# A change to a kernel

A Trainium2 kernel in raw Bass. Each change is traced through the code before it is run; then its result is given, and at the end why.

## The inputs

From the reference program:

~~~python
kernel_name = 'mk_gnn_resnorm_d1_gnn_r8_608c05'
~~~

The reference program's inputs, by name, type and shape:

~~~text
x: float32 [6250, 256]
src: int32 [200000]
dst: int32 [200000]
L0_gnn_W_gc: float32 [256, 256]
L0_gnn_b_gc: float32 [256]
L0_gnn_W_res: float32 [256, 256]
L0_gnn_b_res: float32 [256]
L0_gnn_Wg: float32 [256, 64]
L0_gnn_bg: float32 [64]
L0_gnn_w1: float32 [64, 256, 512]
L0_gnn_b1: float32 [64, 512]
L0_gnn_w2: float32 [64, 512, 256]
L0_gnn_b2: float32 [64, 256]
L0_gnn_gamma: float32 [256]
L0_gnn_beta: float32 [256]
~~~

## The kernel

This version passes the check below. Parts that the changes do not touch are left out, as marked.

~~~python
import concourse.bass as bass
from concourse import mybir
from contextlib import ExitStack
F32 = mybir.dt.float32
BF16 = mybir.dt.bfloat16
I32 = mybir.dt.int32
U32 = mybir.dt.uint32
I16 = mybir.dt.int16
ALU = mybir.AluOpType
ACT = mybir.ActivationFunctionType
AX = mybir.AxisListType
P = 128
N, D, EDGES = 6250, 256, 200000
H, EX, TOPK, CAP = 512, 64, 2, 1024
BN_EPS = LN_EPS = 1e-5
NT = -(-N // P)
LAST = N - (NT - 1) * P
NPAD = NT * P
EB = -(-EDGES // (P * P))
EFULL = EDGES // P
ETAIL = EDGES - EFULL * P
CPG = 8
COLS = EB * P
GCOLS = COLS // CPG
RING = 6
HOTS = 2
GROUPS = -(-EDGES // (P * CPG))
STEPS = -(-GROUPS // RING)
LASTQ = GROUPS - (STEPS - 1) * RING
HB = 32
HQ = 2
HSTEPS = -(-(-(-EDGES // P)) // (HQ * HB))
SLOTCH = CAP // P
SC = EX * SLOTCH
MAIN = 3
TG = 7
NB = NT // TG
PAD_SRC = NPAD - 1
PAD_DST = 50 * P
UNUSED = 1.0e6
POOL_SCALES = tuple(range(2, NB))
DVE_NORMS = 4
DK, HK = D // P, H // P
def graph_moe_kernel(nc, x, src, dst, W_gc, b_gc, W_res, b_res, Wg, bg, w1, b1, w2, b2, gamma, beta, out):
    ctx = ExitStack()
    with ctx:
        def sb(name, shape, dt=F32):
            return ctx.enter_context(nc.sbuf_tensor(name, shape, dt))
        def sem(name):
            return ctx.enter_context(nc.semaphore(name))
        table = nc.dram_tensor("table", (NPAD, D), F32, kind="Internal").ap()
        nodes = nc.dram_tensor("nodes", (NPAD, D), F32, kind="Internal").ap()
        y2 = nc.dram_tensor("y2", (TOPK * NPAD, D), F32, kind="Internal").ap()
        xs = sb("xs", [P, NT, D])
        acc = sb("acc", [P, NT, D + 1])
        ident = sb("ident", [P, P])
        ones = sb("ones", [P, P])
        ones_last = sb("ones_last", [P, P])
        pcol = sb("pcol", [P, 1])
        iota_f = sb("iota_f", [P, P])
        iota_b = sb("iota_b", [P, P], BF16)
# ... lines 62 to 69 left out
        acc_flat = acc[:, :, :].rearrange("p t d -> p (t d)")
        raw_src = acc_flat[:, 0:COLS].bitcast(I32).rearrange("p (b e) -> p b e", e=P)
        raw_dst = acc_flat[:, COLS:2 * COLS].bitcast(I32).rearrange("p (b e) -> p b e", e=P)
        loT = acc_flat[:, 2 * COLS:2 * COLS + COLS // 2].bitcast(BF16)
        hiT = acc_flat[:, 2 * COLS + COLS // 2:3 * COLS].bitcast(BF16)
        srcT = sb("srcT", [P, COLS])
        dstT = sb("dstT", [P, COLS])
        high0 = RING // 2 * CPG * (D + 1)
        stage = sb("stage", [P, high0 + CPG * P])
        ring_low = sb("ring", [P, RING // 2, CPG, D + 1])
        ring_high = stage[:, 0:high0].rearrange("p (q j r) -> p q j r", q=RING // 2, j=CPG)
        ring_idx = sb("ring_idx", [P, RING, CPG], I32)
        hot_low = sb("hot", [P, CPG, P])
        hot = (hot_low[:, :, :], stage[:, high0:high0 + CPG * P].rearrange("p (j d) -> p j d", j=CPG))
        slots = sb("slots", [P, 2, SC], I32)
        hotx = slots[:, :, :].rearrange("p a s -> p (a s)").bitcast(F32).rearrange("p (j d) -> p j d", j=CPG)
        dstx = sb("dstx", [P, CPG])
        dstq = sb("dstq", [P, HOTS, CPG])
        neg_tile = sb("neg_tile", [P, NT])
        neg_base = sb("neg_base", [P, GCOLS])
        mnmx = sb("mnmx", [P, 2, EB])
        rng_f = sb("rng_f", [EB, 2, P // CPG])
        rng_i = sb("rng_i", [EB, 2, P // CPG], I32)
        rng = sb("rng", [1, 2, GCOLS])
        code = sb("code", [1, GCOLS], I32)
        deg = sb("deg", [P, NT])
        rs = sb("rs", [P, NT])
# ... lines 97 to 138 left out
        def piece(n):
            taken_to[0] += n
            return arena[:, taken_to[0] - n:taken_to[0]]
# ... lines 142 to 151 left out
        mean, var, vroot, scale = xS, yS, tS[:, 0:DK, :].rearrange("p c r -> p (c r)"), tS[:, DK:2 * DK, :].rearrange("p c r -> p (c r)")
        slot_idx = sb("slot_idx", [P, 2, 2, MAIN], I32)
        xtra_idx = sb("xtra_idx", [P, 2], I32)
        stats = srcT[:, 0:TG * 6].rearrange("p (t s) -> p t s", s=6)
        mv = srcT[:, TG * 6:TG * 6 + 2 * NT].rearrange("p (t s) -> p t s", s=2)
        banks = [ctx.enter_context(nc.psum_tensor(f"bank{i}", [P, 512], F32)) for i in range(8)]
        lo_hot = stage[:, 0:HQ * HB * P // 2].bitcast(BF16).rearrange("p (b n c) -> p b n c", b=HQ, c=HB)
        hi0 = HQ * HB * P // 2
        hi_hot = stage[:, hi0:hi0 + HQ * HB * NT // 2].bitcast(BF16).rearrange("p (b t c) -> p b t c", b=HQ, c=HB)
        ring_flat = ring_low[:, :, :, :].rearrange("p a b c -> p (a b c)")
        iota_n = ring_flat[:, 0:P * HB // 2].bitcast(BF16).rearrange("p (n c) -> p n c", c=HB)
        s0 = 2 * TG * D
        SFX = 656
        sfx = stage[0:1, s0:s0 + 2 * SFX].rearrange("o (a g) -> o a g", a=2)
        code_f = stage[0:1, s0 + 2 * SFX:s0 + 2 * SFX + GCOLS]
        sfx_one = code[:, :].bitcast(F32)
        scaled = stage[:, 0:2 * TG * D].rearrange("p (b t d) -> p b t d", b=2, t=TG)
        ini = sem("ini")
        const_p = sem("const_p")
        const_d = sem("const_d")
        src_loaded, dst_loaded, x_loaded, w_loaded = sem("src_loaded"), sem("dst_loaded"), sem("x_loaded"), sem("w_loaded")
        srch_f, dst_f = sem("srch_f"), sem("dst_f")
        tr_done, tr_copied = sem("tr_done"), sem("tr_copied")
        hots_ready, hist_mm = sem("hots_ready"), sem("hist_mm")
        mm_tr, mm_red, mm_row, nb_done = sem("mm_tr"), sem("mm_red"), sem("mm_row"), sem("nb_done")
        deg_ready, deg_sqrt, rs_ready = sem("deg_ready"), sem("deg_sqrt"), sem("rs_ready")
        h_ready = sem("h_ready")
        table_buf = [sem("table_buf0"), sem("table_buf1")]
        acc_zero = sem("acc_zero")
        code_ready = sem("code_ready")
        idx_ready = sem("idx_ready")
# ... lines 183 to 215 left out
        def nth(e, par):
            return e // 2 if isinstance(e, int) else (e - par) // 2
        def landed(e, par):
            return nth(e, par) * 16 + 16
        def prior_scatter(e, par):
            return nth(e, par) * 16
        def out_bank(k):
            return banks[6 + k % 2][:, 0:D]
        def ring(q):
            return ring_low[:, q, :, :] if q < RING // 2 else ring_high[:, q - RING // 2, :, :]
        block = ctx.enter_context(nc.Block())
        T_BANKS = (4, 5, 6, 7)
        NTR = -(-EB // 4)
        LISTS = 3
        def group_code(eng, g):
            return eng.value_load(code[0:1, bass.ds(g, 1)], min_val=0, max_val=(1 << 24) - 1)
        def field(eng, c, k):
            return nc.s_assert_within(eng.snap((c >> (6 * k)) & 63), 0, NT if k > 1 else NT - 1,
                                      skip_runtime_bounds_check_because="the tables hold tiles below NT")
        def a_tile(t):
            return nc.s_assert_within(t, 0, NT - 1, skip_runtime_bounds_check_because="the codes hold tiles below NT")
        DEPTH = 3
        def ticks_of_group(eng, c, tick):
            before = field(eng, c, 2)
            now = field(eng, c, 3)
            with eng.If(now > before):
                i = a_tile(before)
                def behind(k, stage):
                    with eng.If(i > k - 1):
                        stage(nc.s_assert_within(i - k, 0, NT - 1 - k,
                                                 skip_runtime_bounds_check_because="the branch holds it above zero"))
                tick(i, behind)
# ... lines 248 to 252 left out
                    def behind(k, stage):
                        with eng.If(t > k - 1):
                            stage(nc.s_assert_within(t - k, 0, NT - 1 - k,
                                                     skip_runtime_bounds_check_because="the branch holds it above zero"))
                    tick(t, behind)
            for t in range(NT, NT + DEPTH):
                def behind(k, stage):
                    if t - k < NT:
                        stage(t - k)
                tick(None, behind)
        def inv_sqrt(dve, r, s, d):
            dve.reciprocal(r, s)
            dve.drain()
            dve.tensor_tensor(s, r, r, ALU.mult)
            dve.drain()
            dve.tensor_tensor(s, s, d, ALU.mult)
            dve.drain()
            dve.tensor_scalar(s, s, -0.5, 1.5, ALU.mult, ALU.add)
            dve.drain()
            dve.tensor_tensor(r, r, s, ALU.mult)
        @block.sync
        def _(sp):
            sp.wait_ge(ini, 1)
            for raw, edges, loaded in ((raw_src, src, src_loaded), (raw_dst, dst, dst_loaded)):
# ... lines 277 to 279 left out
                sp.dma_start(raw[0:r, nb, :], edges[nb * P * P:EFULL * P].rearrange("(r e) -> r e", e=P)).then_inc(loaded, 16)
                sp.dma_start(raw[r:r + 1, nb, 0:ETAIL], edges[EFULL * P:EDGES].rearrange("(r e) -> r e", r=1)).then_inc(loaded, 16)
            sp.dma_start(xs[:, 0:NT - 1, :], x[0:(NT - 1) * P, :].rearrange("(t p) d -> p t d", p=P)).then_inc(x_loaded, 16)
            sp.dma_start(xs[0:LAST, NT - 1, :], x[(NT - 1) * P:N, :]).then_inc(x_loaded, 16)
            sp.dma_start(wgc[:, :, :], W_gc.rearrange("(k p) n -> p k n", p=P)).then_inc(w_loaded, 16)
            sp.dma_start(wres[:, :, :], W_res.rearrange("(k p) n -> p k n", p=P)).then_inc(w_loaded, 16)
# ... lines 286 to 290 left out
            y2v = y2.rearrange("(p r) d -> p (r d)", p=P)
            with sp.Fori(0, TOPK * NPAD // P // 2) as i:
                sp.dma_start(y2v[:, bass.ds(i * (2 * D), 2 * D)], zeros[:, :]).then_inc(y2_zeroed, 16)
            sp.wait_ge(mm_red, 1)
            sp.dma_start(rng[0:1, 0, :], rng_f[:, 0, :]).then_inc(mm_row, 16)
            sp.dma_start(rng[0:1, 1, :], rng_f[:, 1, :]).then_inc(mm_row, 16)
            for g in range(NB):
                sp.wait_ge(h_ready, g + 1)
                tv = table[g * TG * P:(g + 1) * TG * P, :].rearrange("(t p) r -> p t r", p=P)
                sp.dma_start(tv, scaled[:, g % 2, :, :]).then_inc(table_buf[g % 2], 16)
            def weights(e, par, first):
                if not first:
                    for k in range(MAIN):
                        sp.wait_ge(l1_done[k], e - 1)
                sp.dma_start(w1s[:, par, :, :], w1[bass.ds(e, 1), :, :].rearrange("o (k p) h -> p (o k) h", p=P)).then_inc(w1_in[par], 16)
                if not first:
                    for k in range(MAIN):
                        sp.wait_ge(l2_done[k], e - 1)
                    sp.wait_ge(out_ready, MAIN * e - MAIN)
                sp.dma_start(w2s[:, par, :, :], w2[bass.ds(e, 1), :, :].rearrange("o (j p) d -> p (o j) d", p=P)).then_inc(w2_in[par], 16)
                sp.dma_start(b2s[:, par, :], b2[bass.ds(e, 1), :].rearrange("o d -> (o d)").partition_broadcast(P)).then_inc(b2_in[par], 16)
# ... lines 312 to 340 left out
            sp.dma_start(out[(NT - 1) * P:N, :], acc[0:LAST, NT - 1, 0:D]).then_inc(stored, 16)
            sp.wait_ge(stored, 16 * (NB + 1))
        @block.gpsimd
        def _(pool):
            pool.iota(iota_f[:, :], pattern=[[1, P]], base=0, channel_multiplier=0,
                      allow_small_or_imprecise_dtypes=True).then_inc(const_p, 1)
            pool.iota(iota_b[:, :], pattern=[[1, P]], base=0, channel_multiplier=0,
                      allow_small_or_imprecise_dtypes=True).then_inc(const_p, 1)
            pool.iota(pcol[:, :], pattern=[[0, 1]], base=0, channel_multiplier=1,
                      allow_small_or_imprecise_dtypes=True).then_inc(const_p, 1)
            pool.iota(iota_s[:, :], pattern=[[1, SC]], base=0, channel_multiplier=0,
                      allow_small_or_imprecise_dtypes=True).then_inc(const_p, 1)
            pool.iota(neg_tile[:, :], pattern=[[-P, NT]], base=0, channel_multiplier=0,
                      allow_small_or_imprecise_dtypes=True).then_inc(const_p, 1)
            pool.iota(hnum[:, :, :], pattern=[[NT, TOPK], [1, NT]], base=1, channel_multiplier=0,
                      allow_small_or_imprecise_dtypes=True).then_inc(const_p, 1)
            pool.memset(acc_flat[:, 3 * COLS:], 0.0).then_inc(acc_zero, 1)
            pool.iota(iota_n, pattern=[[1, P], [0, HB]], base=0, channel_multiplier=0,
                      allow_small_or_imprecise_dtypes=True).then_inc(const_p, 1)
            pool.wait_ge(rs_ready, 1)
            pool.memset(ring_low[:, :, :, D:D + 1], 1.0).then_inc(const_p, 1)
            pool.memset(acc_flat[:, 0:3 * COLS], 0.0).then_inc(acc_zero, 1)
            pool.wait_ge(const_p, 8)
            node_reg, row_reg = pool.alloc_register("last_node"), pool.alloc_register("last_row")
            pool.reg_mov(node_reg, N - 1)
            pool.reg_mov(row_reg, TOPK * NPAD - 1)
            last_node, last_row = node_reg, row_reg
            def start():
                pool.sem_inc(pool_starts, 1)
            for q in range(2):
                pool.wait_ge(table_buf[q], 16 * ((NB + 1 - q) // 2))
            def gather(it, first, final=False):
                for q in range(LASTQ if final else RING):
                    if first and q == RING // 2:
                        pool.wait_ge(code_ready, 1)
                        pool.memset(ring_high[:, :, :, D:D + 1], 1.0).then_inc(high_ones, 1)
                    pool.wait_ge(idx_ready, it * RING + (q + 1))
                    if not first:
                        pool.wait_ge(acc_added, it * RING + (q - RING + 1))
                    start()
                    for j in range(CPG):
                        pool.indirect_dma_start(
                            out=ring(q)[:, j, 0:D], out_offset=None, in_=table[:, :],
                            in_offset=bass.IndirectOffsetOnAxis(ap=ring_idx[:, q, j:j + 1], axis=0),
                            bounds_check=last_node, oob_is_err=False).then_inc(gath[q], 16)
# ... lines 386 to 396 left out
            def load_slots(e, par, first):
                if not first:
                    pool.wait_ge(tokens_t, e - 1)
                    start()
                pool.tensor_copy(slot_idx[:, par, 0, :], gidx[:, bass.ds(e * SLOTCH, MAIN)]).then_inc(slot_copied, 1)
                pool.wait_ge(slot_copied, e + 1)
                start()
                for k in range(MAIN):
                    pool.indirect_dma_start(
                        out=xg[:, par, k, :], out_offset=None, in_=nodes[:, :],
                        in_offset=bass.IndirectOffsetOnAxis(ap=slot_idx[:, par, 0, k:k + 1], axis=0),
                        bounds_check=last_node, oob_is_err=False).then_inc(gathered[par][k], 16)
# ... lines 409 to 448 left out
            def chunks_of(e):
                return pool.value_load(nch_i[0:1, bass.ds(e, 1)], min_val=1, max_val=SLOTCH)
            def expert(e, par, first, ahead=True):
                extra_chunks(e, chunks_of(e))
                if ahead:
                    load_slots(e + 2, par, False)
                store_slots(e, par, first)
# ... lines 456 to 471 left out
            for g in POOL_SCALES:
                yv = acc[:, g * TG:(g + 1) * TG, 0:D]
                pool.tensor_tensor(yv, yv, scale[:, :].unsqueeze(1).to_broadcast([P, TG, D]), ALU.mult).then_inc(pool_scaled, 1)
        @block.scalar
        def _(act):
            n = 0
            for which in range(LISTS):
                target = (loT, hiT, dstT)[which]
                for c in range(NTR):
# ... lines 481 to 483 left out
                    n += 1
            act.wait_ge(deg_ready, 1)
            act.activation(tmp[:, :], deg[:, :], ACT.Sqrt).then_inc(deg_sqrt, 1)
            act.sem_inc(nd_stored, 16)
            act.sem_inc(nd_yst, 1)
            act.wait_ge(b1_t, 1)
            act.activation(b1T[:, :, :], banks[3][:, 0:HK * EX], ACT.Copy)
            act.drain()
            act.wait_ge(code_ready, 1)
            def indices(it, q, first):
                if not first:
                    act.wait_ge(gath[q], it * (16 * CPG))
                act.activation(ring_idx[:, q, :], srcT[:, bass.ds((it * RING + q) * CPG, CPG)], ACT.Copy).then_inc(idx_ready, 1)
            def tick(i, behind):
                if i is not None:
                    act.wait_ge(nd_deg, i + 1)
                    act.activation(mS[:, :], acc[:, bass.ds(i, 1), 0:D], ACT.Copy)
                    act.activation(xS[:, :], xs[:, bass.ds(i, 1), :], ACT.Copy).then_inc(nd_in, 1)
                    act.activation(tmp[:, bass.ds(i, 1)], deg[:, bass.ds(i, 1)], ACT.Sqrt).then_inc(nd_sqrt, 1)
                def transposed_y(t):
                    act.wait_ge(nd_ytr, t + 1)
                    act.activation(ytS[:, :, :], banks[5][:, 0:D], ACT.Copy).then_inc(nd_yt, 1)
# ... lines 506 to 509 left out
                def keep_y(t):
                    act.wait_ge(nd_y, t + 1)
                    act.dma_start(nodes[bass.ds(t * P, P), :], yS[:, :]).then_inc(nd_stored, 16)
                    act.activation(acc[:, bass.ds(t, 1), 0:D], yS[:, :], ACT.Copy).then_inc(nd_yst, 1)
                behind(1, keep_y)
                if i is not None:
# ... lines 516 to 522 left out
                    act.drain()
                    act.activation(r, s, ACT.Identity, scale=r).then_inc(nd_root, 1)
            LEAD = RING
            for q in range(LEAD):
                indices(0, q, True)
            def step(it, first):
                for q in range(RING):
                    ahead = q + LEAD
                    indices(it + ahead // RING, ahead % RING, first and ahead < RING)
                    ticks_of_group(act, group_code(act, it * RING + q), tick)
# ... lines 533 to 557 left out
                def hidden(k):
                    for j in range(HK):
                        last = act.activation(h1[:, k, j, :], banks[2 + k][:, j * P:(j + 1) * P], ACT.Gelu,
                                              bias=b1e[:, j:j + 1])
                    last.then_inc(h1_ready[k], 1)
# ... lines 563 to 584 left out
            def normalise(g):
                act.wait_ge(roots_ready, g + 1)
                for t in range(TG if g < NB - 1 else TG - DVE_NORMS):
                    tile = g * TG + t
                    last = act.activation(acc[:, tile, 0:D], acc[:, tile, 0:D], ACT.Identity, bias=deg[:, tile:tile + 1],
                                          scale=rs[:, tile:tile + 1])
                last.then_inc(normed, 1)
            for g in range(NB):
                act.wait_ge(lnvar_ready, g + 1)
                act.activation(tmp[:, g * TG:(g + 1) * TG], deg[:, g * TG:(g + 1) * TG], ACT.Sqrt).then_inc(lnvar_sqrt, 1)
                if g:
                    normalise(g - 1)
            normalise(NB - 1)
        @block.vector
        def _(dve):
# ... lines 600 to 607 left out
            dve.memset(valid[:, :], 1.0)
            dve.wait_ge(const_p, 6)
            dve.tensor_scalar(ident[:, :], iota_f[:, :], pcol[:, 0:1], None, ALU.is_equal)
            dve.tensor_scalar(tri[:, :], iota_f[:, :], pcol[:, 0:1], None, ALU.is_gt)
            dve.drain()
            dve.tensor_scalar(valid[:, NT - 1:NT], pcol[:, :], float(LAST), None, ALU.is_lt)
            dve.drain()
# ... lines 615 to 617 left out
            dve.wait_ge(src_loaded, 48)
            s_lo, s_hi = stage[:, 0:COLS].bitcast(I32), stage[:, COLS:2 * COLS].bitcast(I32)
            flat = raw_src[:, :, :].rearrange("p b e -> p (b e)")
            dve.tensor_scalar(s_lo, flat, P - 1, None, ALU.bitwise_and)
            dve.drain()
            dve.tensor_copy(stage[:, 2 * COLS:3 * COLS], s_lo).then_inc(srch_f, 1)
            dve.tensor_scalar(s_hi, flat, 7, None, ALU.arith_shift_right)
            dve.drain()
            dve.tensor_copy(stage[:, 3 * COLS:4 * COLS], s_hi).then_inc(srch_f, 1)
            dve.wait_ge(dst_loaded, 48)
            dstf = srcT[:, :]
            dve.tensor_copy(dstf, raw_dst[:, :, :].rearrange("p b e -> p (b e)")).then_inc(dst_f, 1)
            dve.drain()
            dv = dstf.rearrange("p (b e) -> p b e", e=P)
            dve.tensor_reduce(mnmx[:, 0, :], dv, op=ALU.min, axis=AX.X)
            dve.tensor_reduce(mnmx[:, 1, :], dv, op=ALU.max, axis=AX.X).then_inc(dst_f, 1)
            dve.wait_ge(tr_copied, 2 * NTR)
            dve.wait_ge(const_p, 7)
            def hist(i, first):
                for q in range(HQ):
                    if not first:
                        dve.wait_ge(hist_mm, i * HQ + (q - HQ + 1))
                    cols = bass.ds((i * HQ + q) * HB, HB)
                    dve.tensor_tensor(lo_hot[:, q, :, :], iota_n, loT[:, cols].unsqueeze(1).to_broadcast([P, P, HB]),
                                      ALU.is_equal)
                    dve.tensor_tensor(hi_hot[:, q, :, :], iota_n[:, 0:NT, :],
                                      hiT[:, cols].unsqueeze(1).to_broadcast([P, NT, HB]),
                                      ALU.is_equal).then_inc(hots_ready, 1)
            hist(0, True)
            with dve.Fori(1, HSTEPS) as i:
                hist(i, False)
            dve.wait_ge(tr_copied, LISTS * NTR)
            dve.scalar_tensor_tensor(srcT[:, :], hiT[:, :], float(P), loT[:, :], ALU.mult, ALU.add)
            dve.wait_ge(hist_mm, HQ * HSTEPS)
            dve.tensor_scalar(deg[:, :], banks[0][:, 0:NT], 1.0, None, ALU.max).then_inc(deg_ready, 1)
            dve.wait_ge(deg_sqrt, 1)
            inv_sqrt(dve, rs[:, :], tmp[:, :], deg[:, :])
            dve.drain().then_inc(rs_ready, 1)
            def scale_nodes(g):
                if g >= 2:
                    dve.wait_ge(table_buf[g % 2], 16 * (g // 2))
                for t in range(TG):
                    tile = g * TG + t
                    last = dve.tensor_scalar(scaled[:, g % 2, t, :], xs[:, tile, :], rs[:, tile:tile + 1], None, ALU.mult)
                last.then_inc(h_ready, 1)
            dve.wait_ge(x_loaded, 32)
            scale_nodes(0)
            scale_nodes(1)
            dve.wait_ge(mm_tr, 1)
            mt = banks[1][0:EB, 0:2 * P].rearrange("p (a g c) -> p a g c", a=2, c=CPG)
            dve.tensor_reduce(rng_f[:, 0, :], mt[:, 0, :, :], op=ALU.min, axis=AX.X)
# ... lines 669 to 673 left out
            dve.drain()
            dve.tensor_scalar(rng_f[:, :, :], rng_i[:, :, :], float(NT - 1), None, ALU.min).then_inc(mm_red, 1)
            dve.memset(sfx[:, :, :], float(NT))
            dve.memset(sfx_one[:, :], 1.0)
            for g in range(2, NB):
                scale_nodes(g)
            dve.wait_ge(mm_row, 32)
            dve.tensor_copy(sfx[:, 0, 0:GROUPS], rng[:, 0, 0:GROUPS])
            a, k = 0, 1
            while k < GROUPS:
                dve.drain()
# ... lines 685 to 696 left out
            dve.drain()
            dve.tensor_copy(code[:, :], code_f[:, :]).then_inc(code_ready, 1)
            dve.wait_ge(nb_done, 1)
            dve.tensor_scalar(neg_base[:, :], banks[1][:, 0:GCOLS], -float(P), None, ALU.mult)
            dve.wait_ge(acc_zero, 2)
            dve.wait_ge(w_loaded, 16 * 7)
            dve.tensor_tensor(bias[:, :], bias[:, :], yS[:, :], ALU.add)
            dve.drain()
            extra = dve.alloc_register("dve_extra")
            dve.reg_mov(extra, 0)
            def one_hots(it, q, first=False):
                g = it * RING + q
                if not (first and q < HOTS):
                    dve.wait_ge(group_mm, it * RING + (q - HOTS + 1))
                dve.tensor_scalar(dstq[:, q % HOTS, :], dstT[:, bass.ds(g * CPG, CPG)], neg_base[:, bass.ds(g, 1)], None, ALU.add)
                dve.drain()
                dve.tensor_tensor(hot[q % HOTS], iota_b[:, :].unsqueeze(1).to_broadcast([P, CPG, P]),
                                  dstq[:, q % HOTS, :].unsqueeze(2).to_broadcast([P, CPG, P]), ALU.is_equal).then_inc(hot_ready, 1)
            def extras(g, c):
                first_tile, last_tile = field(dve, c, 0), field(dve, c, 1)
                with dve.If(last_tile > first_tile):
                    with dve.Fori(first_tile + 1, last_tile + 1) as tile:
                        t = a_tile(tile)
                        dve.reg_add(extra, extra, 1)
                        n = dve.snap(extra, min_val=1, max_val=GROUPS * NT)
                        dve.drain()
                        dve.tensor_scalar(dstx[:, :], dstT[:, bass.ds(g * CPG, CPG)], neg_tile[:, bass.ds(t, 1)], None, ALU.add)
                        dve.drain()
                        dve.tensor_tensor(hotx[:, :, :], iota_b[:, :].unsqueeze(1).to_broadcast([P, CPG, P]),
                                          dstx[:, :].unsqueeze(2).to_broadcast([P, CPG, P]), ALU.is_equal).then_inc(hotx_ready, 1)
                        dve.drain()
                        dve.wait_ge(groupx_mm, n)
                        dve.tensor_tensor(acc[:, bass.ds(t, 1), :], acc[:, bass.ds(t, 1), :],
                                          banks[2][:, 0:D + 1], ALU.add)
                return first_tile
            def tick(i, behind):
                if i is not None:
                    dve.drain()
                    dve.tensor_scalar(deg[:, bass.ds(i, 1)], acc[:, bass.ds(i, 1), D:D + 1], 1.0, None, ALU.max).then_inc(nd_deg, 1)
                def project(t):
                    r = rs[:, bass.ds(t, 1)]
                    dve.wait_ge(nd_root, t + 1)
                    dve.wait_ge(nd_proj, t + 1)
                    dve.wait_ge(nd_stored, t * 16 + 16)
                    dve.wait_ge(nd_yst, t + 1)
                    dve.tensor_tensor(yS[:, :], banks[4][:, D:2 * D], bias[:, :], ALU.add)
                    dve.drain()
                    dve.scalar_tensor_tensor(yS[:, :], banks[4][:, 0:D], r, yS[:, :], ALU.mult, ALU.add).then_inc(nd_y, 1)
# ... lines 745 to 798 left out
            def step(it, first, final=False):
                for q in range(LASTQ if final else RING):
                    g = it * RING + q
                    if q + 1 < (LASTQ if final else RING):
                        one_hots(it, q + 1, first)
                    elif not final:
                        one_hots(it + 1, 0)
                    c = group_code(dve, g)
                    first_tile = extras(g, c)
                    dve.drain()
                    dve.wait_ge(group_mm, g + 1)
                    dve.tensor_tensor(acc[:, bass.ds(first_tile, 1), :], acc[:, bass.ds(first_tile, 1), :],
                                      banks[q % 2][:, 0:D + 1], ALU.add).then_inc(acc_added, 1)
                    ticks_of_group(dve, c, tick)
# ... lines 813 to 852 left out
            def to_sbuf(e):
                dve.wait_ge(tokens_t, e + 1)
                dve.tensor_copy(xgT[:, 0:2, :, :], banks[0][:, :])
                dve.tensor_copy(xgT[:, 2, :, :], banks[1][:, 0:D]).then_inc(tokens_s, 1)
            nextra = dve.alloc_register("dve_nextra")
            dve.reg_mov(nextra, 0)
            def extra_chunks(e, par, nch):
                with dve.If(nch > MAIN):
                    with dve.Fori(MAIN, nch) as k:
                        dve.reg_add(nextra, nextra, 1)
                        n = dve.snap(nextra, min_val=1, max_val=EX * SLOTCH)
                        dve.wait_ge(xtra_t, n)
                        dve.tensor_copy(xgTx[:, :, :], banks[1][:, D:2 * D]).then_inc(xtra_s, 1)
                        dve.wait_ge(b2_in[par], landed(e, par))
                        dve.wait_ge(xtra_l2, n)
                        dve.tensor_tensor(outx[:, :], banks[6][:, 0:D], b2s[:, par, :], ALU.add).then_inc(xtra_out, 1)
            def expert(e, par, first, final=False):
                nch = dve.value_load(nch_i[0:1, bass.ds(e, 1)], min_val=1, max_val=SLOTCH)
                extra_chunks(e, par, nch)
                if not final:
                    to_sbuf(e + 1)
                dve.wait_ge(b2_in[par], landed(e, par))
                for k in range(MAIN):
                    dve.wait_ge(l2_done[k], e + 1)
                    if not first:
                        dve.wait_ge(scattered[par][k], prior_scatter(e, par))
                    dve.tensor_tensor(outs[:, par, k, :], out_bank(k), b2s[:, par, :], ALU.add).then_inc(out_ready, 1)
# ... lines 880 to 912 left out
            def group_roots(g):
                v, root = deg[:, g * TG:(g + 1) * TG], rs[:, g * TG:(g + 1) * TG]
                dve.wait_ge(lnvar_sqrt, g + 1)
                inv_sqrt(dve, root, tmp[:, g * TG:(g + 1) * TG], v)
                dve.drain()
                dve.scalar_tensor_tensor(v, mv[:, g * TG:(g + 1) * TG, 0], -1.0, root, ALU.mult, ALU.mult).then_inc(roots_ready, 1)
# ... lines 919 to 945 left out
        def _(pe):
            pe.wait_ge(const_d, 1)
            n = 0
            for which in range(LISTS):
# ... lines 950 to 952 left out
                else:
                    pe.wait_ge(dst_f, 1)
                    lists = srcT[:, :]
                for c in range(NTR):
# ... lines 957 to 962 left out
                    n += 1
            pe.wait_ge(dst_f, 2)
            for a in range(2):
                last = pe.transpose(banks[1][0:EB, a * P:(a + 1) * P], mnmx[:, a, :], ident[:, :])
            last.then_inc(mm_tr, 1)
            def hist(i, first, final=False):
                for q in range(HQ):
                    pe.wait_ge(hots_ready, i * HQ + (q + 1))
                    for c in range(HB):
                        last = pe.matmul(banks[0][:, 0:NT], lo_hot[:, q, :, c], hi_hot[:, q, :, c],
                                         start=first and q == 0 and c == 0, stop=final and q == HQ - 1 and c == HB - 1,
                                         skip_group_check=True)
                    last.then_inc(hist_mm, 1)
            hist(0, True)
            with pe.Fori(1, HSTEPS - 1) as i:
                hist(i, False)
            hist(HSTEPS - 1, False, True)
            pe.wait_ge(mm_row, 32)
            pe.matmul(banks[1][:, 0:GCOLS], ones[0:1, :], rng[0:1, 0, :], start=True, stop=True).then_inc(nb_done, 1)
            pe.wait_ge(code_ready, 1)
            extra = pe.alloc_register("pe_extra")
            pe.reg_mov(extra, 0)
            def multiply(bank, hots, q, done):
                for j in range(CPG):
                    last = pe.matmul(bank[:, 0:D + 1], hots[:, j, :], ring(q)[:, j, :], start=j == 0, stop=j == CPG - 1)
                last.then_inc(done, 1)
# ... lines 989 to 991 left out
                def places(t):
                    pe.wait_ge(nd_pick, t + (DEPTH + 1))
                    pe.matmul(banks[2][:, 5 * EX:6 * EX], tri[:, :], picked[:, :], start=True, stop=False)
                    pe.matmul(banks[2][:, 5 * EX:6 * EX], ones_b[:, :], taken[:, :], start=False, stop=True).then_inc(nd_rank, 1)
                behind(2, places)
                def slots(t):
                    pe.wait_ge(nd_sel, t + (DEPTH + 1))
                    for k in range(TOPK):
                        for a in range(2):
                            last = pe.matmul(banks[6 + a][:, :], lo1[:, k, a, :], sel[:, k, :], start=False, stop=False,
                                             skip_group_check=True)
                    last.then_inc(nd_slot, 1)
# ... lines 1004 to 1010 left out
                def transpose_y(t):
                    pe.wait_ge(nd_y, t + 1)
                    for k in range(DK):
                        last = pe.transpose(banks[5][:, k * P:(k + 1) * P], yS[:, k * P:(k + 1) * P], ident[:, :])
                    last.then_inc(nd_ytr, 1)
# ... lines 1016 to 1023 left out
                def logits(t):
                    pe.wait_ge(nd_yt, t + 1)
                    for k in range(DK):
                        last = pe.matmul(banks[5][:, D:D + EX], ytS[:, k, :], wg[:, k, :], start=k == 0, stop=k == DK - 1)
                    last.then_inc(nd_logit, 1)
# ... lines 1029 to 1039 left out
            def step(it, first, final=False):
                for q in range(LASTQ if final else RING):
                    g = it * RING + q
                    c = group_code(pe, g)
                    first_tile, last_tile = field(pe, c, 0), field(pe, c, 1)
                    pe.wait_ge(gath[q], it * (16 * CPG) + 16 * CPG)
                    if first and q == RING // 2:
                        pe.wait_ge(high_ones, 1)
                    pe.wait_ge(hot_ready, g + 1)
                    if not (first and q < 2):
                        pe.wait_ge(acc_added, g - 1)
                    multiply(banks[q % 2], hot[q % HOTS], q, group_mm)
                    with pe.If(last_tile > first_tile):
                        with pe.Fori(first_tile + 1, last_tile + 1) as t:
                            pe.reg_add(extra, extra, 1)
                            n = pe.snap(extra, min_val=1, max_val=GROUPS * NT)
                            pe.wait_ge(hotx_ready, n)
                            multiply(banks[2], hotx, q, groupx_mm)
                    ticks_of_group(pe, c, tick)
# ... lines 1059 to 1068 left out
            def transpose_tokens(e, par):
                for k in range(MAIN):
                    pe.wait_ge(gathered[par][k], prior_scatter(e, par) + 16)
                    for c in range(DK):
                        last = pe.transpose(banks[k // 2][:, (k % 2) * D + c * P:(k % 2) * D + (c + 1) * P],
                                            xg[:, par, k, c * P:(c + 1) * P], ident[:, :])
                last.then_inc(tokens_t, 1)
            def first_layer(bank, par, xt, done):
                for j in range(HK):
                    for c in range(DK):
                        last = pe.matmul(bank[:, j * P:(j + 1) * P], w1s[:, par, c, j * P:(j + 1) * P], xt[:, c, :],
                                         start=c == 0, stop=c == DK - 1)
                last.then_inc(done, 1)
            def second_layer(dst, par, h, *done):
                for j in range(HK):
                    last = pe.matmul(dst, h[:, j, :], w2s[:, par, j, :], start=j == 0, stop=j == HK - 1)
                return last
# ... lines 1086 to 1155 left out
_INS = ['x', 'src', 'dst', 'L0_gnn_W_gc', 'L0_gnn_b_gc', 'L0_gnn_W_res', 'L0_gnn_b_res', 'L0_gnn_Wg', 'L0_gnn_bg',
        'L0_gnn_w1', 'L0_gnn_b1', 'L0_gnn_w2', 'L0_gnn_b2', 'L0_gnn_gamma', 'L0_gnn_beta']
_OUTS = [((6250, 256), 'float32')]
def kernel(**inputs):
# ... lines 1160 to 1165 left out
    for name in _INS:
        a = _np.ascontiguousarray(inputs[name])
        arrays[f"in_{name}_dram"] = a
        args.append(nc.dram_tensor(f"in_{name}_dram", a.shape, _mybir.dt.from_np(a.dtype), kind="ExternalInput").ap())
    for i, (shape, dtype) in enumerate(_OUTS):
        dt = _mybir.dt.from_np(_np.dtype(dtype))
        args.append(nc.dram_tensor(f"out_{i}_dram", shape, dt, kind="ExternalOutput").ap())
# ... lines 1173 to 1176 left out
~~~

## The check

Each version is built for the chip and then run in the instruction-level simulator with its race detector on. The run must end, and the outputs must be finite and agree with the reference within bounds. A version can fail by a data race, a semaphore race, a deadlock, NaN or inf, wrong values, a read of memory that it has not written, or a refusal by the build. The simulator fills memory that was never written with NaN and refuses most reads of bytes that still belong to an earlier tile.

## Change 1, to the kernel above

~~~diff
--- before.py
+++ after.py
@@ -29,7 +29,6 @@
 LASTQ = GROUPS - (STEPS - 1) * RING
 HB = 32
 HQ = 2
-HSTEPS = -(-(-(-EDGES // P)) // (HQ * HB))
 SLOTCH = CAP // P
 SC = EX * SLOTCH
 MAIN = 3
@@ -41,6 +40,9 @@
 POOL_SCALES = tuple(range(2, NB))
 DVE_NORMS = 4
 DK, HK = D // P, H // P
+LO = 64
+HI = NPAD // LO
+HBATCH = -(-(-(-EDGES // P)) // HB)
 def graph_moe_kernel(nc, x, src, dst, W_gc, b_gc, W_res, b_res, Wg, bg, w1, b1, w2, b2, gamma, beta, out):
     ctx = ExitStack()
     with ctx:
@@ -55,6 +57,8 @@
         acc = sb("acc", [P, NT, D + 1])
         ident = sb("ident", [P, P])
         ones = sb("ones", [P, P])
+        eye_hi = sb("eye_hi", [LO, P])
+        deg_lo = sb("deg_lo", [LO, 2, NT])
         ones_last = sb("ones_last", [P, P])
         pcol = sb("pcol", [P, 1])
         iota_f = sb("iota_f", [P, P])
@@ -70,8 +74,6 @@
         acc_flat = acc[:, :, :].rearrange("p t d -> p (t d)")
         raw_src = acc_flat[:, 0:COLS].bitcast(I32).rearrange("p (b e) -> p b e", e=P)
         raw_dst = acc_flat[:, COLS:2 * COLS].bitcast(I32).rearrange("p (b e) -> p b e", e=P)
-        loT = acc_flat[:, 2 * COLS:2 * COLS + COLS // 2].bitcast(BF16)
-        hiT = acc_flat[:, 2 * COLS + COLS // 2:3 * COLS].bitcast(BF16)
         srcT = sb("srcT", [P, COLS])
         dstT = sb("dstT", [P, COLS])
         high0 = RING // 2 * CPG * (D + 1)
@@ -83,6 +85,8 @@
         hot = (hot_low[:, :, :], stage[:, high0:high0 + CPG * P].rearrange("p (j d) -> p j d", j=CPG))
         slots = sb("slots", [P, 2, SC], I32)
         hotx = slots[:, :, :].rearrange("p a s -> p (a s)").bitcast(F32).rearrange("p (j d) -> p j d", j=CPG)
+        loT = hot_low[:, :, :].rearrange("p j d -> p (j d)")[:, 0:COLS // 2].bitcast(BF16)
+        hiT = slots[:, 0:2, :].rearrange("p a s -> p (a s)").bitcast(F32)[:, 0:COLS // 2].bitcast(BF16)
         dstx = sb("dstx", [P, CPG])
         dstq = sb("dstq", [P, HOTS, CPG])
         neg_tile = sb("neg_tile", [P, NT])
@@ -155,17 +159,20 @@
         stats = srcT[:, 0:TG * 6].rearrange("p (t s) -> p t s", s=6)
         mv = srcT[:, TG * 6:TG * 6 + 2 * NT].rearrange("p (t s) -> p t s", s=2)
         banks = [ctx.enter_context(nc.psum_tensor(f"bank{i}", [P, 512], F32)) for i in range(8)]
-        lo_hot = stage[:, 0:HQ * HB * P // 2].bitcast(BF16).rearrange("p (b n c) -> p b n c", b=HQ, c=HB)
-        hi0 = HQ * HB * P // 2
-        hi_hot = stage[:, hi0:hi0 + HQ * HB * NT // 2].bitcast(BF16).rearrange("p (b t c) -> p b t c", b=HQ, c=HB)
+        lo_hot = stage[:, 0:HQ * HB * LO // 2].bitcast(BF16).rearrange("p (b n c) -> p b n c", b=HQ, c=HB)
+        hi0 = HQ * HB * LO // 2
+        hi_hot = stage[:, hi0:hi0 + HQ * HB * HI // 2].bitcast(BF16).rearrange("p (b t c) -> p b t c", b=HQ, c=HB)
         ring_flat = ring_low[:, :, :, :].rearrange("p a b c -> p (a b c)")
-        iota_n = ring_flat[:, 0:P * HB // 2].bitcast(BF16).rearrange("p (n c) -> p n c", c=HB)
-        s0 = 2 * TG * D
+        iota_n = ring_flat[:, 0:HI * HB // 2].bitcast(BF16).rearrange("p (n c) -> p n c", c=HB)
+        GB = TG * D
+        s0 = 3 * GB
         SFX = 656
         sfx = stage[0:1, s0:s0 + 2 * SFX].rearrange("o (a g) -> o a g", a=2)
         code_f = stage[0:1, s0 + 2 * SFX:s0 + 2 * SFX + GCOLS]
         sfx_one = code[:, :].bitcast(F32)
-        scaled = stage[:, 0:2 * TG * D].rearrange("p (b t d) -> p b t d", b=2, t=TG)
+        scaled = [home[:, b * GB:(b + 1) * GB].rearrange("p (t d) -> p t d", t=TG)
+                  for home in (stage, ring_flat) for b in range(3)]
+        SCALED = len(scaled)
         ini = sem("ini")
         const_p = sem("const_p")
         const_d = sem("const_d")
@@ -173,10 +180,11 @@
         srch_f, dst_f = sem("srch_f"), sem("dst_f")
         tr_done, tr_copied = sem("tr_done"), sem("tr_copied")
         hots_ready, hist_mm = sem("hots_ready"), sem("hist_mm")
+        hist_out, hist_nodes = sem("hist_out"), sem("hist_nodes")
         mm_tr, mm_red, mm_row, nb_done = sem("mm_tr"), sem("mm_red"), sem("mm_row"), sem("nb_done")
         deg_ready, deg_sqrt, rs_ready = sem("deg_ready"), sem("deg_sqrt"), sem("rs_ready")
         h_ready = sem("h_ready")
-        table_buf = [sem("table_buf0"), sem("table_buf1")]
+        ha_ready, table_first, table_rest = sem("ha_ready"), sem("table_first"), sem("table_rest")
         acc_zero = sem("acc_zero")
         code_ready = sem("code_ready")
         idx_ready = sem("idx_ready")
@@ -223,6 +231,7 @@
             return banks[6 + k % 2][:, 0:D]
         def ring(q):
             return ring_low[:, q, :, :] if q < RING // 2 else ring_high[:, q - RING // 2, :, :]
+        iota_ps = banks[5][:, 3 * P:4 * P]
         block = ctx.enter_context(nc.Block())
         T_BANKS = (4, 5, 6, 7)
         NTR = -(-EB // 4)
@@ -291,13 +300,10 @@
             y2v = y2.rearrange("(p r) d -> p (r d)", p=P)
             with sp.Fori(0, TOPK * NPAD // P // 2) as i:
                 sp.dma_start(y2v[:, bass.ds(i * (2 * D), 2 * D)], zeros[:, :]).then_inc(y2_zeroed, 16)
-            sp.wait_ge(mm_red, 1)
-            sp.dma_start(rng[0:1, 0, :], rng_f[:, 0, :]).then_inc(mm_row, 16)
-            sp.dma_start(rng[0:1, 1, :], rng_f[:, 1, :]).then_inc(mm_row, 16)
             for g in range(NB):
-                sp.wait_ge(h_ready, g + 1)
+                sp.wait_ge((h_ready, ha_ready)[g % 2], g // 2 + 1)
                 tv = table[g * TG * P:(g + 1) * TG * P, :].rearrange("(t p) r -> p t r", p=P)
-                sp.dma_start(tv, scaled[:, g % 2, :, :]).then_inc(table_buf[g % 2], 16)
+                sp.dma_start(tv, scaled[g % SCALED]).then_inc(table_rest if g else table_first, 16)
             def weights(e, par, first):
                 if not first:
                     for k in range(MAIN):
@@ -354,21 +360,22 @@
                       allow_small_or_imprecise_dtypes=True).then_inc(const_p, 1)
             pool.iota(hnum[:, :, :], pattern=[[NT, TOPK], [1, NT]], base=1, channel_multiplier=0,
                       allow_small_or_imprecise_dtypes=True).then_inc(const_p, 1)
-            pool.memset(acc_flat[:, 3 * COLS:], 0.0).then_inc(acc_zero, 1)
-            pool.iota(iota_n, pattern=[[1, P], [0, HB]], base=0, channel_multiplier=0,
+            pool.iota(iota_n, pattern=[[1, HI], [0, HB]], base=0, channel_multiplier=0,
                       allow_small_or_imprecise_dtypes=True).then_inc(const_p, 1)
-            pool.wait_ge(rs_ready, 1)
-            pool.memset(ring_low[:, :, :, D:D + 1], 1.0).then_inc(const_p, 1)
-            pool.memset(acc_flat[:, 0:3 * COLS], 0.0).then_inc(acc_zero, 1)
-            pool.wait_ge(const_p, 8)
+            pool.memset(acc_flat[:, 2 * COLS:], 0.0).then_inc(acc_zero, 1)
+            pool.wait_ge(srch_f, 2)
+            pool.wait_ge(dst_f, 1)
+            pool.memset(acc_flat[:, 0:2 * COLS], 0.0).then_inc(acc_zero, 1)
             node_reg, row_reg = pool.alloc_register("last_node"), pool.alloc_register("last_row")
             pool.reg_mov(node_reg, N - 1)
             pool.reg_mov(row_reg, TOPK * NPAD - 1)
             last_node, last_row = node_reg, row_reg
             def start():
                 pool.sem_inc(pool_starts, 1)
-            for q in range(2):
-                pool.wait_ge(table_buf[q], 16 * ((NB + 1 - q) // 2))
+            pool.wait_ge(table_first, 16)
+            pool.wait_ge(table_rest, 16 * (NB - 1))
+            pool.memset(ring_low[:, :, :, D:D + 1], 1.0).then_inc(const_p, 1)
+            pool.wait_ge(const_p, 8)
             def gather(it, first, final=False):
                 for q in range(LASTQ if final else RING):
                     if first and q == RING // 2:
@@ -486,10 +493,19 @@
             act.activation(tmp[:, :], deg[:, :], ACT.Sqrt).then_inc(deg_sqrt, 1)
             act.sem_inc(nd_stored, 16)
             act.sem_inc(nd_yst, 1)
+            act.wait_ge(x_loaded, 32)
+            act.wait_ge(rs_ready, 1)
+            for g in range(1, NB, 2):
+                for t in range(TG):
+                    tile = g * TG + t
+                    last = act.activation(scaled[g][:, t, :], xs[:, tile, :], ACT.Identity, scale=rs[:, tile:tile + 1])
+                last.then_inc(ha_ready, 1)
+            act.wait_ge(mm_red, 1)
+            act.dma_start(rng[0:1, 0, :], rng_f[:, 0, :]).then_inc(mm_row, 16)
+            act.dma_start(rng[0:1, 1, :], rng_f[:, 1, :]).then_inc(mm_row, 16)
             act.wait_ge(b1_t, 1)
             act.activation(b1T[:, :, :], banks[3][:, 0:HK * EX], ACT.Copy)
             act.drain()
-            act.wait_ge(code_ready, 1)
             def indices(it, q, first):
                 if not first:
                     act.wait_ge(gath[q], it * (16 * CPG))
@@ -525,6 +541,7 @@
             LEAD = RING
             for q in range(LEAD):
                 indices(0, q, True)
+            act.wait_ge(code_ready, 1)
             def step(it, first):
                 for q in range(RING):
                     ahead = q + LEAD
@@ -608,6 +625,7 @@
             dve.memset(valid[:, :], 1.0)
             dve.wait_ge(const_p, 6)
             dve.tensor_scalar(ident[:, :], iota_f[:, :], pcol[:, 0:1], None, ALU.is_equal)
+            dve.tensor_scalar(eye_hi[:, :], iota_f[0:LO, :], -float(LO), pcol[0:LO, 0:1], ALU.add, ALU.is_equal)
             dve.tensor_scalar(tri[:, :], iota_f[:, :], pcol[:, 0:1], None, ALU.is_gt)
             dve.drain()
             dve.tensor_scalar(valid[:, NT - 1:NT], pcol[:, :], float(LAST), None, ALU.is_lt)
@@ -618,10 +636,10 @@
             dve.wait_ge(src_loaded, 48)
             s_lo, s_hi = stage[:, 0:COLS].bitcast(I32), stage[:, COLS:2 * COLS].bitcast(I32)
             flat = raw_src[:, :, :].rearrange("p b e -> p (b e)")
-            dve.tensor_scalar(s_lo, flat, P - 1, None, ALU.bitwise_and)
+            dve.tensor_scalar(s_lo, flat, LO - 1, None, ALU.bitwise_and)
             dve.drain()
             dve.tensor_copy(stage[:, 2 * COLS:3 * COLS], s_lo).then_inc(srch_f, 1)
-            dve.tensor_scalar(s_hi, flat, 7, None, ALU.arith_shift_right)
+            dve.tensor_scalar(s_hi, flat, 6, None, ALU.arith_shift_right)
             dve.drain()
             dve.tensor_copy(stage[:, 3 * COLS:4 * COLS], s_hi).then_inc(srch_f, 1)
             dve.wait_ge(dst_loaded, 48)
@@ -633,36 +651,39 @@
             dve.tensor_reduce(mnmx[:, 1, :], dv, op=ALU.max, axis=AX.X).then_inc(dst_f, 1)
             dve.wait_ge(tr_copied, 2 * NTR)
             dve.wait_ge(const_p, 7)
-            def hist(i, first):
-                for q in range(HQ):
+            def hist(i, first, n=HQ):
+                for q in range(n):
                     if not first:
                         dve.wait_ge(hist_mm, i * HQ + (q - HQ + 1))
                     cols = bass.ds((i * HQ + q) * HB, HB)
-                    dve.tensor_tensor(lo_hot[:, q, :, :], iota_n, loT[:, cols].unsqueeze(1).to_broadcast([P, P, HB]),
-                                      ALU.is_equal)
-                    dve.tensor_tensor(hi_hot[:, q, :, :], iota_n[:, 0:NT, :],
-                                      hiT[:, cols].unsqueeze(1).to_broadcast([P, NT, HB]),
+                    dve.tensor_tensor(lo_hot[:, q, :, :], iota_n[:, 0:LO, :],
+                                      loT[:, cols].unsqueeze(1).to_broadcast([P, LO, HB]), ALU.is_equal)
+                    dve.tensor_tensor(hi_hot[:, q, :, :], iota_n[:, :, :],
+                                      hiT[:, cols].unsqueeze(1).to_broadcast([P, HI, HB]),
                                       ALU.is_equal).then_inc(hots_ready, 1)
             hist(0, True)
-            with dve.Fori(1, HSTEPS) as i:
+            with dve.Fori(1, HBATCH // HQ) as i:
                 hist(i, False)
+            hist(HBATCH // HQ, False, HBATCH % HQ)
             dve.wait_ge(tr_copied, LISTS * NTR)
-            dve.scalar_tensor_tensor(srcT[:, :], hiT[:, :], float(P), loT[:, :], ALU.mult, ALU.add)
-            dve.wait_ge(hist_mm, HQ * HSTEPS)
-            dve.tensor_scalar(deg[:, :], banks[0][:, 0:NT], 1.0, None, ALU.max).then_inc(deg_ready, 1)
+            dve.scalar_tensor_tensor(srcT[:, :], hiT[:, :], float(LO), loT[:, :], ALU.mult, ALU.add)
+            dve.wait_ge(hist_mm, HBATCH)
+            dve.tensor_copy(deg_lo[:, :, :], banks[0][0:LO, 0:HI].rearrange("p (t a) -> p a t", a=2)).then_inc(hist_out, 1)
+            dve.wait_ge(hist_nodes, 1)
+            dve.tensor_scalar(deg[:, :], banks[0][:, P:P + NT], 1.0, None, ALU.max).then_inc(deg_ready, 1)
             dve.wait_ge(deg_sqrt, 1)
             inv_sqrt(dve, rs[:, :], tmp[:, :], deg[:, :])
             dve.drain().then_inc(rs_ready, 1)
             def scale_nodes(g):
-                if g >= 2:
-                    dve.wait_ge(table_buf[g % 2], 16 * (g // 2))
+                if g >= SCALED:
+                    dve.wait_ge(table_first, 16)
                 for t in range(TG):
                     tile = g * TG + t
-                    last = dve.tensor_scalar(scaled[:, g % 2, t, :], xs[:, tile, :], rs[:, tile:tile + 1], None, ALU.mult)
+                    last = dve.tensor_scalar(scaled[g % SCALED][:, t, :], xs[:, tile, :], rs[:, tile:tile + 1], None, ALU.mult)
                 last.then_inc(h_ready, 1)
             dve.wait_ge(x_loaded, 32)
             scale_nodes(0)
-            scale_nodes(1)
+            scale_nodes(2)
             dve.wait_ge(mm_tr, 1)
             mt = banks[1][0:EB, 0:2 * P].rearrange("p (a g c) -> p a g c", a=2, c=CPG)
             dve.tensor_reduce(rng_f[:, 0, :], mt[:, 0, :, :], op=ALU.min, axis=AX.X)
@@ -675,9 +696,10 @@
             dve.tensor_scalar(rng_f[:, :, :], rng_i[:, :, :], float(NT - 1), None, ALU.min).then_inc(mm_red, 1)
             dve.memset(sfx[:, :, :], float(NT))
             dve.memset(sfx_one[:, :], 1.0)
-            for g in range(2, NB):
-                scale_nodes(g)
+            scale_nodes(4)
+            scale_nodes(6)
             dve.wait_ge(mm_row, 32)
+            dve.drain()
             dve.tensor_copy(sfx[:, 0, 0:GROUPS], rng[:, 0, 0:GROUPS])
             a, k = 0, 1
             while k < GROUPS:
@@ -701,6 +723,8 @@
             dve.wait_ge(acc_zero, 2)
             dve.wait_ge(w_loaded, 16 * 7)
             dve.tensor_tensor(bias[:, :], bias[:, :], yS[:, :], ALU.add)
+            dve.drain()
+            dve.tensor_copy(iota_ps, iota_f[:, :])
             dve.drain()
             extra = dve.alloc_register("dve_extra")
             dve.reg_mov(extra, 0)
@@ -710,7 +734,7 @@
                     dve.wait_ge(group_mm, it * RING + (q - HOTS + 1))
                 dve.tensor_scalar(dstq[:, q % HOTS, :], dstT[:, bass.ds(g * CPG, CPG)], neg_base[:, bass.ds(g, 1)], None, ALU.add)
                 dve.drain()
-                dve.tensor_tensor(hot[q % HOTS], iota_b[:, :].unsqueeze(1).to_broadcast([P, CPG, P]),
+                dve.tensor_tensor(hot[q % HOTS], iota_ps.unsqueeze(1).to_broadcast([P, CPG, P]),
                                   dstq[:, q % HOTS, :].unsqueeze(2).to_broadcast([P, CPG, P]), ALU.is_equal).then_inc(hot_ready, 1)
             def extras(g, c):
                 first_tile, last_tile = field(dve, c, 0), field(dve, c, 1)
@@ -722,7 +746,7 @@
                         dve.drain()
                         dve.tensor_scalar(dstx[:, :], dstT[:, bass.ds(g * CPG, CPG)], neg_tile[:, bass.ds(t, 1)], None, ALU.add)
                         dve.drain()
-                        dve.tensor_tensor(hotx[:, :, :], iota_b[:, :].unsqueeze(1).to_broadcast([P, CPG, P]),
+                        dve.tensor_tensor(hotx[:, :, :], iota_ps.unsqueeze(1).to_broadcast([P, CPG, P]),
                                           dstx[:, :].unsqueeze(2).to_broadcast([P, CPG, P]), ALU.is_equal).then_inc(hotx_ready, 1)
                         dve.drain()
                         dve.wait_ge(groupx_mm, n)
@@ -965,18 +989,21 @@
             for a in range(2):
                 last = pe.transpose(banks[1][0:EB, a * P:(a + 1) * P], mnmx[:, a, :], ident[:, :])
             last.then_inc(mm_tr, 1)
-            def hist(i, first, final=False):
-                for q in range(HQ):
+            def hist(i, first, n=HQ, final=False):
+                for q in range(n):
                     pe.wait_ge(hots_ready, i * HQ + (q + 1))
                     for c in range(HB):
-                        last = pe.matmul(banks[0][:, 0:NT], lo_hot[:, q, :, c], hi_hot[:, q, :, c],
-                                         start=first and q == 0 and c == 0, stop=final and q == HQ - 1 and c == HB - 1,
+                        last = pe.matmul(banks[0][0:LO, 0:HI], lo_hot[:, q, :, c], hi_hot[:, q, :, c],
+                                         start=first and q == 0 and c == 0, stop=final and q == n - 1 and c == HB - 1,
                                          skip_group_check=True)
                     last.then_inc(hist_mm, 1)
             hist(0, True)
-            with pe.Fori(1, HSTEPS - 1) as i:
+            with pe.Fori(1, HBATCH // HQ) as i:
                 hist(i, False)
-            hist(HSTEPS - 1, False, True)
+            hist(HBATCH // HQ, False, HBATCH % HQ, True)
+            pe.wait_ge(hist_out, 1)
+            pe.matmul(banks[0][:, P:P + NT], ident[0:LO, :], deg_lo[:, 0, :], start=True, stop=False)
+            pe.matmul(banks[0][:, P:P + NT], eye_hi[:, :], deg_lo[:, 1, :], start=False, stop=True).then_inc(hist_nodes, 1)
             pe.wait_ge(mm_row, 32)
             pe.matmul(banks[1][:, 0:GCOLS], ones[0:1, :], rng[0:1, 0, :], start=True, stop=True).then_inc(nb_done, 1)
             pe.wait_ge(code_ready, 1)
~~~

### Trace

1. The diff, in order.
 - Constants: `HSTEPS` goes; `LO`=64, `HI`=98 and `HBATCH`=49 come.
 - New SBUF: `eye_hi` and `deg_lo`, 512 + 392 bytes per partition.
 - `loT` and `hiT` move from `acc` to `hot_low` and `slots`.
 - `lo_hot`, `hi_hot` and `iota_n` are resized; `s0` is 3*GB; `scaled` becomes six buffers in `stage` and `ring_flat`.
 - Semaphores: `hist_out`, `hist_nodes`, `ha_ready`, `table_first` and `table_rest` come; `table_buf` goes.
 - `iota_ps` is `banks[5]` columns 384 to 511.
 - SP: the table loop has new waits, and the `rng` DMAs leave.
 - Pool: memsets and waits are reordered.
 - ACT: it scales odd groups, issues the `rng` DMAs, and waits on `code_ready` later.
 - DVE: new split, histogram tail, degree fold, even groups, `iota_ps` copy and reads.
 - PE: new histogram shape and two fold matmuls on bank 0.

2. Do the moved lists fit? `COLS`=13*128=1664, so each bf16 list takes 832 words. `hot_low` has 8*128=1024 words and `slots` has 2*512=1024. ACT fills them under `tr_copied`. DVE reads them in the histogram and in `scalar_tensor_tensor`, and later writes `hot_low` and `hotx` itself from the same queue, after several drains. Early writers of `slots` are not among the printed lines.

3. Histogram trips. 1563 columns give 49 batches. `hist(0, True)` makes two, `Fori(1, 24)` makes 46, and the tail `hist(24, False, 1)` makes one. The tail's DVE wait is 24*2+(0-2+1)=47, the matmul batch that last read slot 0. PE waits `hots_ready` 49 and sets `stop` at q=0. DVE then waits `hist_mm` 49. The last columns are 1536 to 1567, inside 1664. `iota_n` holds 98 rows, and values up to 97 are exact in bf16. `hi_hot` ends at 2048+3136=5184 words of `stage`'s 7192.

4. Is the fold correct? A node is hi*64+lo with hi=2t+a, hence t*128+a*64+lo. `"p (t a) -> p a t"` gives `deg_lo[lo, a, t]`. `ident[0:LO, :]` sends a=0 to rows 0 to 63. `eye_hi` is 1 where m-64 equals k, sending a=1 to rows 64 to 127. Both matmuls write columns 128 to 176. The first has `start=True`, which clears bank 0's bits, but PE waits `hist_out` and the counts are already copied. DVE waits `hist_nodes` before reading. Values and order agree, and `srcT` is rebuilt with `float(LO)`.

5. Scaled buffers. GB=1792. Three end at 5376 of `stage`, and three end at 5376 of the ring's 6168. `code_f` ends at 5376+1312+208=6896, inside 7192. ACT writes g=1,3,5 after `rs_ready`, which follows DVE's `hist_mm` wait and all its `iota_n` reads, so the old histogram bytes are dead. DVE writes 0,2,4,6; g=6 reuses buffer 0 after `table_first` 16, which only g=0's DMA raises. SP waits h1, ha1, h2, ha2, h3, ha3, h4; each is reached. Pool waits `table_first` 16 and `table_rest` 96 before writing ones into `ring_low`. The ring high half also waits `code_ready`. No reuse is open here.

6. Could the ACT queue deadlock? The `rng` DMAs wait `mm_red`, which DVE raises after groups 0 and 2 and `mm_tr`; none of these needs ACT's later work. `mm_row` 32 has both DMAs. The early `indices` read `srcT`, written before `rs_ready`. No cycle appears in the printed lines.

7. Early `acc` clearing. Pool clears from 2*COLS at once, and no list lives there now. It clears 0:2*COLS after `srch_f` 2, following both reads of `flat`, and `dst_f` 1, which is attached to the `raw_dst` copy. `mnmx` reads `srcT`. DVE still waits `acc_zero` 2. `const_p` reaches 8 with the ring memset, and `iota_n` is still its seventh.

8. `iota_ps` operands. The copy writes fp32 to PSUM, then DVE drains. The compare has one PSUM input and one SBUF input, so it is legal. Earlier list transposes into bank 5 are finished, since `tr_copied` 12 was waited on. Printed tick code writes columns 0 to 319 of bank 5, disjoint from 384 to 511. `start` clears bits and not data, so the bytes survive.

9. Disjoint bytes leave the bank question: is anyone else in bank 5 while DVE reads it? `one_hots` reads `iota_ps` for every group through aggregation. PE runs `pe.wait_ge(nd_y, t + 1)`, then `pe.transpose(banks[5][:, k * P:(k + 1) * P], ...)`, and later logits into `banks[5][:, D:D + EX]`. ACT reads `banks[5][:, 0:D]`. The Trainium skill's PSUM page says TensorE writing while VectorE reads one bank and quadrant is a collision, even at disjoint columns; the hardware does not stall.

10. What orders those accesses? Take a tick whose `project(t)` raises `nd_y`. PE may start transposing from then on. DVE finishes its tick and goes to the next `step` slot, where `one_hots(it, q + 1, first)` waits only `group_mm` for the group one before the one being built. In a middle slot it=5, q=2, it builds g=33 after `group_mm` 32. PE posted that in slot g=31's `multiply`, before running that slot's tick, so it says nothing about PE's bank 5 work there. `hot_ready` orders PE's later multiply after the compare, but not PE's transpose or logits of the earlier tick. DVE's `choose` may wait on logits, but `choose` and part of `tick` are left out, so a same-tick wait cannot be excluded.

11. Does another engine's semaphore close it? `nd_ytr` and `nd_yt` go to ACT and PE. `acc_added` is raised by DVE and holds PE's multiply, before the tick. In the printed lines nothing makes DVE wait for PE's bank 5 transposes before the next compare. The reverse holds at `nd_y`: compares already issued precede it, later ones do not.

12. Weighing. Histogram, fold, buffers, clearing and queues close on printed waits. The one open place is `iota_ps` sharing bank 5 with PE's transposes and logits during aggregation. If races are judged at bank level, the first fault met is a PSUM bank conflict between DVE's one-hot read and PE's write. A pass would need a wait in the unseen tick lines, or detection by bytes only. The forecast is a data race, with moderate confidence.

Verdict before the run: it fails with a data race (chance of passing: 42 in 100).

### Result

The version passed the check. It also gave the right result on a Trainium2 chip.

## Why change 1 passed

A near version failed with a data race:

~~~text
RaceCondition: Single-core race (core 0)
WRITE(stage) without proper synchronization with prior op WRITE(stage) which is DVE instruction #147, but this WRITE is only synchronized with DVE instructions through #146.
Prior Instruction I-2906 : DVE Memset out=[dt.float32@stage_set+5376:[[7192, 1], [1, 1312]]] mode=Const constant=1111752704 
Current Instruction I-2924 : DVE TensorCopy wait:S[mm_row]>=32 out=[dt.float32@stage_set+5376:[[7192, 1], [1, 196]]] in=[dt.float32@rng_set:[[416, 1], [1, 196]]] 
~~~

From that version to this one:

~~~diff
--- before.py
+++ after.py
@@ -700,4 +700,5 @@
             scale_nodes(6)
             dve.wait_ge(mm_row, 32)
+            dve.drain()
             dve.tensor_copy(sfx[:, 0, 0:GROUPS], rng[:, 0, 0:GROUPS])
             a, k = 0, 1
~~~

`iota_ps` in bank 5 held in this run. The place that most easily breaks is the reuse of `sfx` on DVE. `dve.memset(sfx[:, :, :], float(NT))` writes 1312 words of `stage` from 5376, and `dve.tensor_copy(sfx[:, 0, 0:GROUPS], rng[:, 0, 0:GROUPS])` then overwrites 196 of them. The message states the rule: a DVE write needs synchronization with an earlier DVE write to the same bytes, and queue order alone is not accepted.

`dve.wait_ge(mm_row, 32)` does not cover the memset. `mm_row` comes from ACT's DMAs, which wait `mm_red`, raised just before the memset. That fits the message: the copy is synchronized only through #146, and the memset is #147. `scale_nodes(6)` waits only `table_first`, from group 0's DMA.

The passing kernel had the same pair. There `scale_nodes(6)` waited `table_buf[0]` for 48, which needs group 4's DMA. SP issued it after `h_ready` 5, raised by DVE after the memset. The rebuilt scaling loses that chain, and the added `dve.drain()` replaces it. The PSUM page says drain waits for the engine to go fully idle. The run without the drain fails on exactly this pair.

The trace in hindsight. Step 1 does not list the added `dve.drain()` after `dve.wait_ge(mm_row, 32)`, and step 5 ends "No reuse is open here" after checking only `scaled`, `code_f` and the ring. The memset and the copy of `sfx` were never paired. Following `mm_row` back to `mm_red`, which precedes the memset, would have shown that the drain carries the order.

Steps 9 to 11 correctly note that bank 5 is shared, but step 12 turned a missing printed wait into a forecast. Step 10 also misnames the wait in `one_hots`: `group_mm` 32 is posted by g=31, the group two before g=33, not one before. Printed lines order part of it: a compare issued before `project(t)` precedes `nd_y`, and ACT raises `nd_yt` after its bank 5 read, before PE's logits. A DVE wait on the logits within the same tick would order the rest; such a wait is likely, but the deciding lines are not printed. The passing version still shares the bank, and both the simulator and the chip run gave the right result.

To carry over. When a rewrite replaces semaphore waits between two writes to the same bytes on one engine other than TensorE, trace each remaining wait back to the compute instruction of that engine whose increment it rests on (a trailing nop or `sem_inc` is not enough), and check that this is the first write or lies after it, or that a drain stands between.
